# A change to a kernel

A Trainium2 kernel in raw Bass. Each change is traced through the code before it is run; then its result is given, and at the end why.

## The inputs

The reference program's inputs, by name, type and shape:

~~~text
L0_attn_x: float32 [2, 2048, 256]
L0_attn_Wq: float32 [256, 2048]
L0_attn_Wk: float32 [256, 2048]
L0_attn_Wv: float32 [256, 2048]
L0_attn_Wo: float32 [2048, 256]
L0_attn_betas: float32 [1, 16, 1, 128]
L0_ffn_gate_w: float32 [32, 256]
L0_ffn_gate_bias: float32 [32]
L0_ffn_w1: float32 [32, 256, 128]
L0_ffn_w2: float32 [32, 128, 256]
L0_ffn_w3: float32 [32, 256, 128]
L0_ffn_shared_gate: float32 [256, 256]
L0_ffn_shared_up: float32 [256, 256]
L0_ffn_shared_down: float32 [256, 256]
~~~

## The kernel

This version passes the check below. Parts that the changes do not touch are left out, as marked.

~~~python
import math
import concourse.bass as bass
from concourse import mybir
from contextlib import ExitStack
fp32 = mybir.dt.float32
fp32r = mybir.dt.float32r
u32 = mybir.dt.uint32
i32 = mybir.dt.int32
ALU = mybir.AluOpType
ACT = mybir.ActivationFunctionType
AX = mybir.AxisListType
B, S, D = 2, 2048, 256
H, DK = 16, 128
SEG = 64
BLK = 2 * SEG
NBLK = S // BLK
NC = D // 128
HG = 4
NG = H // HG
T = HG * B
ZC = DK + 1
E, F, FS = 32, 128, 256
GR, GE = 4, 8
TOPK = 4
N = B * S
PIECES = H
QR = SEG // PIECES
CAP = 2 * (256 * TOPK // E)
ROW = D + E
# ... lines 30 to 42 left out
def link_on(eng, sem, base, noted=None):
    count = [0]
    def link(ins, alone=False):
# ... lines 46 to 51 left out
def layer(nc, ctx, io, scratch, out):
    def sb(name, shape, dt=fp32):
        return ctx.enter_context(nc.sbuf_tensor(name, shape, dt))
    def sem(name):
        return ctx.enter_context(nc.semaphore(name))
# ... lines 57 to 59 left out
    TG = 2
    NTG = NBLK // TG
    FRONT = 4
    PART = (NBLK - 3) * BLK // 2
    RB = 8
    MB = 4
    FC = FS // 128
    QUARTERS = N // QUART
    YB = 4
    NK = NBLK // YB
    NT = NBLK * NG
# ... lines 71 to 75 left out
    WR, WC = 4, 2
    GO, PLACE = [0, 1, 3, 2], [0, 1, 2, 1]
# ... lines 78 to 84 stand in the diff
            size = math.prod(shape[1:])
# ... lines 86 to 95 left out
        w_hi, w_lo = (first.enter_context(nc.sbuf_tensor(name, [128, NG, 3, NC, HG * DK], fp32r))
                      for name in ("w_hi", "w_lo"))
    shared_place = sb("shared_place", [128, 2 * NG * 3 * NC * HG * DK])
    with ExitStack() as first:
        xt_hi, xt_lo = (first.enter_context(nc.sbuf_tensor(name, [128, NC, 2, BLK], fp32r))
                        for name in ("xt_hi", "xt_lo"))
        step_place = first.enter_context(nc.sbuf_tensor("step_place", [128, STEP_PLACE], fp32))
        att_hi, att_lo = (first.enter_context(
            nc.sbuf_tensor(name, [128, PIECES, 3, B * 2 * MR], fp32r)) for name in ("att_hi", "att_lo"))
        wo = first.enter_context(nc.sbuf_tensor("wo", [128, WR, 2, D], fp32r))
        behind = first.enter_context(nc.sbuf_tensor("behind", [128, CAP + 1 + NP], fp32))
    expert_place = sb("expert_place", [128, 2 * NC * 2 * BLK + STEP_PLACE + 6 * PIECES * B * MR * 2
                                       + 2 * WR * D + CAP + 1 + NP])
# ... lines 109 to 114 stand in the diff
    sil = take([128, FC, TG * B * BLK])
    sh = take([128, FC, TG * B * BLK])
    xt = take([128, 5 * TG, NC, B, BLK])
    acc = take([128, NBLK, B, D])
# ... lines 119 to 127 left out
    first_kept = shared_place[:, NG * 3 * NC * HG * DK + PART:NG * 3 * NC * HG * DK + PART + CAP]
    flat_toks = toks[:, :, :].rearrange("p e c -> p (e c)")
    at = 2 * CAP + 2 * BLK
    mid, mid_kept = flat_toks[0:B * E, 0:at], flat_toks[0:B * E, at:at + CAP]
# ... lines 132 to 140 left out
    w2 = we[:, :, EB * NC * 2 * F:EB * (NC * 2 * F + D)].rearrange("p i (e d) -> p i e d", e=EB)
# ... lines 142 to 148 stand in the diff
    pickv = rows_place[0:B * E, at:at + BLK]
# ... lines 150 to 167 left out
    am = [take([128, 2, HG, DK]), take([128, 1, HG, DK])]
# ... lines 169 to 174 stand in the diff
    x_cols = turned[:, :]
    x1t = turned[:, :].rearrange("p (c b t) -> p c b t", c=NC, b=B)
# ... lines 177 to 179 left out
    at = 2 * NC * 2 * BLK + STEP_PLACE
# ... lines 181 to 184 left out
    wo_fourth = expert_place[:, at:at + WR * D]
# ... lines 186 to 192 stand in the diff
    zero = sb("zero", [128, ZEROS])
# ... lines 194 to 207 left out
    wsum = sb("wsum", [128, 3, B])
    desc = sb("desc", [B * E, BLK])
# ... lines 210 to 213 left out
    yt = expert_place[:, 0:NBLK * B * D].rearrange("p (n b d) -> p n b d", n=NBLK, b=B)
    def bank(name):
        return ctx.enter_context(nc.psum_tensor(name, [128, 512], fp32))
    bank_p = [bank("bank_p0"), bank("bank_p1")]
    bank_a, bank_v = bank("bank_a"), bank("bank_v")
# ... lines 219 to 225 left out
    names = ("w_hi_done w_lo_done bt_arrived bt_exp bt_ready bt_stored "
             "rows_arrived ident_ready "
             "gw_arrived gwt_mm gwt_ready const_ready zero_ready zeroed desc_ready "
             "x_arrived xres_arrived x_normed xt_mm xt_hi_ready xt_lo_ready "
# ... lines 230 to 241 stand in the diff
             "wc_ready y_added out_stored").split()
# ... lines 243 to 248 stand in the diff
    acc_arrived = [sem(f"acc_arrived{k}") for k in range(NK)]
    ROUNDS = CAP // 8
    ROWS = [slice(0, SEG), slice(SEG, BLK)]
    FIRST = [[1, 2, 0]] + [[1, 0, 2]] * (NG - 1)
# ... lines 253 to 260 left out
    GATE_STEPS, PICK_STEP, STATS_STEPS, NEWTONS = 20, 15, 5, 3
    LN_STEPS = STATS_STEPS + 3 * NEWTONS
# ... lines 263 to 279 stand in the diff
        return [t[:, :, PLACE[n % NG], :].rearrange("p a (b s m) -> p b s a m", b=B, s=2)[:, :, seg, :, :]
# ... lines 281 to 283 left out
    def _(sp):
        def load_w(g):
            for m in FIRST[g]:
                if g:
                    sp.wait_ge(w_arrived[m], 16 * g)
                w = io[("Wq", "Wk", "Wv")[m]].rearrange("(c p) n -> p c n", p=128)
                sp.dma_start(w_land[:, g, m, :, :], w[:, :, GO[g] * HG * DK:(GO[g] + 1) * HG * DK]
                             ).then_inc(w_arrived[m], 16)
        def load_betas(n):
            if n:
                sp.wait_ge(s["vb_ready"], 2 * n)
            g = n % NG
# ... lines 296 to 320 stand in the diff
            for q in range(4):
                b, part = divmod(q, 2)
                at = b * S + part * PART
                sp.dma_start(first_picks[q * E:(q + 1) * E, :], scratch["picks"][:, at:at + PART]
                             ).then_inc(s["picks_arrived"], 16)
        def body(blk, first, last):
# ... lines 327 to 329 left out
# ... lines 330 to 342 stand in the diff
# ... lines 343 to 363 left out
# ... lines 364 to 369 stand in the diff
# ... lines 370 to 383 left out
        def load_res(half):
# ... lines 385 to 391 stand in the diff
            for b, g, seg, p in parts():
# ... lines 393 to 409 stand in the diff
            sp.wait_ge(s["pickv_ready"], blk + 1)
            for b in range(B):
                at = b * S + (blk - 1) * BLK
# ... lines 413 to 419 left out
        def load_batch(i):
            e = slice(i * EB, (i + 1) * EB)
            for which, n in enumerate(("w1", "w3")):
                sp.dma_start(w13[:, i, :, :, which, :].rearrange("p e c f -> p (e c) f"),
                             io[n][e].rearrange("e (c p) f -> p (e c) f", p=128)
                             ).then_inc(we_arrived[i], 16)
            sp.dma_start(w2[:, i, :, :], io["w2"][e].rearrange("e p d -> p e d")
                         ).then_inc(we_arrived[i], 16)
        def load_columns(g):
            r = slice(g * TG, (g + 1) * TG)
            sp.dma_start(xt[:, XSLOT[g] * TG:(XSLOT[g] + 1) * TG].rearrange("p n a b c -> p n (a b c)"),
                         scratch["x1t"][r].rearrange("n p d -> p n d")).then_inc(xt_arrived[g], 16)
        def shared_loads():
            sp.wait_ge(s["v_mm"], 2 * (NT - NG + 2))
            for t, n in ((sg, "shared_gate"), (su, "shared_up"), (sd, "shared_down")):
                sp.dma_start(t[:, :, :], io[n].rearrange("(c p) f -> p c f", p=128)
                             ).then_inc(s2["shared_arrived"], 16)
            load_columns(0)
            load_columns(1)
        def more_columns():
            sp.wait_ge(s["v_mm"], 2 * (NT - NG + 3))
            load_columns(2)
# ... lines 442 to 487 stand in the diff
# ... lines 488 to 500 left out
        for half in range(2):
            rows = ROWS[half]
            nc.gpsimd.affine_select(out=mask[rows, :], in_=mask[rows, :], compare_op=ALU.is_ge,
                                    fill=MASKED, base=0, pattern=[[-1, SEG]],
# ... lines 505 to 512 stand in the diff
# ... lines 513 to 527 left out
        nc.gpsimd.memset(first_half[:, :], 0.0).then_inc(s2["id_ready"], 1)
        pool.wait_ge(s2["id_ready"], 2)
        nc.gpsimd.memset(first_half[HALF[0], :], 1.0).then_inc(s2["id_ready"], 1)
        nc.gpsimd.iota(spare[:, :], pattern=[[1, CAP]], base=0, channel_multiplier=0,
# ... lines 532 to 547 stand in the diff
                hi, lo, copy = att_parts(n, seg)
                nc.gpsimd.tensor_tensor(lo, copy, hi.bitcast(fp32), ALU.subtract
                                        ).then_inc(s["att_split"], 1)
        def load_wo(k):
# ... lines 552 to 561 stand in the diff
                n = blk * NG + g
                nxt = not (last and g == NG - 1)
                pool.wait_ge(s["s_max"], n + 1)
                nc.gpsimd.tensor_tensor(sm[:, :, :], sm[:, :, :],
                                        smx[:, :].unsqueeze(2).to_broadcast([128, T, SEG]),
                                        ALU.subtract).then_inc(s["s_shifted"], 1)
                if n >= 2:
# ... lines 569 to 581 stand in the diff
                    for seg in range(2):
                        values_kept(n + 1, seg)
                    for seg in range(2):
# ... lines 585 to 599 stand in the diff
# ... lines 600 to 634 left out
    def _(act):
# ... lines 636 to 682 left out
        def read_out(n, seg):
# ... lines 684 to 693 left out
            ins.then_inc(s["am_ready"], 1)
        def attended(n):
            blk, g = divmod(n, NG)
            half = 2 * blk - (2, 1, 1, 0)[g]
# ... lines 698 to 704 stand in the diff
                got = seg_bank[seg][:, :].rearrange("p (b a m) -> p b a m", b=B, a=PIECES)
# ... lines 706 to 717 stand in the diff
# ... lines 718 to 724 left out
        nc.scalar.activation(gwt[:, :, :], bank_s[:, 0:NC * E], ACT.Copy
# ... lines 726 to 731 stand in the diff
        for i in range(1, 3):
# ... lines 733 to 739 stand in the diff
                n = blk * NG + g
                nxt = not (last and g == NG - 1)
# ... lines 742 to 754 left out
# ... lines 755 to 763 stand in the diff
                if g == 3 and not first:
# ... lines 765 to 783 left out
        def logits_exp(blk):
            act.wait_ge(s["lg_mm"], blk)
            nc.scalar.activation(eg[:, :, :], bank_a[:, 0:B * E], ACT.Exp, scale=-1.0
                                 ).then_inc(s["lg_exp"], 1)
        def side_x1t(blk):
            act.wait_ge(s["x1t_mm"], blk)
            act.wait_ge(s["xt_lo_ready"], min(blk + 2, NBLK))
            if blk > NBLK - 2:
                act.wait_ge(s["x1t_stored"], 16 * (blk - 1))
                act.wait_ge(s["lg_mm"], blk - 1)
            nc.scalar.activation(turned[:, :], bank_a[:, :], ACT.Copy).then_inc(s["x1t_ready"], 1)
        def shared_silu(g, fc):
            act.wait_ge(s2["g_mm"], FC * g + fc + 1)
            if g:
                act.wait_ge(s2["sh_ready"], FC * (g - 1) + fc + 1)
            nc.scalar.activation(sil[:, fc, :], bank_g[fc][:, :], ACT.Silu
# ... lines 800 to 815 stand in the diff
# ... lines 816 to 847 left out
# ... lines 848 to 854 stand in the diff
# ... lines 855 to 914 left out
        def delta(n, seg, more=True):
# ... lines 916 to 956 left out
        def out_add(k, bank=bank_v):
# ... lines 958 to 964 left out
            nc.vector.tensor_tensor(rows, rows, bank[:, 0:D], ALU.add).then_inc(s["out_added"], 1)
        def x1_rows(blk):
            return [x_half[(2 * (blk - 1) + f) % 3] for f in range(2)]
        def x1_stats(blk):
            dve.wait_ge(s["out_added"], 2 * QS * blk if blk < NBLK else SLOTS - QS + 1)
            norm_stats(ln_x1, x1_rows(blk), "ln2_step", (blk - 1) * LN_STEPS)
        def x1_newton(blk, first_round, rounds):
# ... lines 972 to 980 stand in the diff
            return link_on(dve, s["gate_step"], (blk - 1) * GATE_STEPS + before, s["dve_noted"])
# ... lines 982 to 1017 left out
        def gate_picks(blk):
# ... lines 1019 to 1023 left out
# ... lines 1024 to 1035 stand in the diff
            dve.wait_ge(s["pickt_mm"], blk)
# ... lines 1037 to 1063 left out
        done_rounds = [0]
        def earliest(count):
            for _ in range(count):
                first_earliest(done_rounds[0])
                done_rounds[0] += 1
# ... lines 1069 to 1083 left out
        for seg in range(2):
# ... lines 1085 to 1095 left out
        def shared_mul(g, fc):
            dve.wait_ge(s2["sil_ready"], FC * g + fc + 1)
            dve.wait_ge(s2["u_mm"], FC * g + fc + 1)
            if g:
                dve.wait_ge(s2["d_mm"], TG * g)
            nc.vector.tensor_tensor(sh[:, fc, :], sil[:, fc, :], bank_u[fc][:, :], ALU.mult
                                    ).then_inc(s2["sh_ready"], 1)
# ... lines 1103 to 1105 left out
            nc.vector.tensor_tensor(a, a, bank_d[k][:, :], ALU.add).then_inc(s2["acc_ready"], 1)
        link = link_on(dve, s2["top_step"], 0)
        def top8(out, values, r):
            link(nc.vector.max(out[:, 8 * r:8 * r + 8], values))
            link(nc.vector.match_replace(out=values, in_to_replace=out[:, 8 * r:8 * r + 8],
                                         in_values=values, imm_value=-1.0))
        dve.wait_ge(s["const_ready"], 3)
        dve.wait_ge(s["bt_stored"], 32)
        def body(blk, first, last):
            for g in range(NG):
# ... lines 1116 to 1147 left out
                    x1_newton(blk, 2, 1)
# ... lines 1149 to 1155 stand in the diff
                state(n, g, 0)
# ... lines 1157 to 1189 left out
                    x1_newton(blk, 0, 1)
# ... lines 1191 to 1197 stand in the diff
                    state_last(n, g, 1)
                    state(n, g, 1)
        def gate(blk):
# ... lines 1201 to 1205 left out
            gate_picks(blk)
# ... lines 1207 to 1223 stand in the diff
        rows = x_half[(2 * NBLK - 1) % 3]
        nc.vector.tensor_tensor(rows, rows, bank_v[:, 0:D], ALU.add).then_inc(s["out_added"], 1)
        x1_stats(NBLK)
# ... lines 1227 to 1239 stand in the diff
                                        mid_kept[b * E:(b + 1) * E, :])
# ... lines 1241 to 1251 stand in the diff
                shared_mul(2, 0)
# ... lines 1253 to 1320 left out
        for i in range(NP + 3):
# ... lines 1322 to 1333 left out
            if i < NP:
                if i % 2 == 0:
                    same_tokens(i // 2)
# ... lines 1337 to 1344 stand in the diff
# ... lines 1345 to 1363 left out
    def _(pe):
        mm = nc.tensor.matmul
        def x_transposes(bank=bank_a):
# ... lines 1367 to 1461 left out
        def attended_transposes(n):
            for seg in range(2):
                pe.wait_ge(s["att_summed"], 2 * n + seg + 1)
                if seg and n >= 2:
                    pe.wait_ge(s["out_added"], 2 * n - 2)
                out = seg_bank[seg][:, :].rearrange("p (b a j q) -> p b a j q", b=B, j=HG, q=QR)
                t = am[0][:, n % 2] if seg == 0 else am[1][:, 0]
                for j in range(HG):
                    ins = nc.tensor.transpose(out[:, :, :, j, :], t[:, j, :], by_piece[seg][:, :])
                ins.then_inc(s["att_mm"], 1)
        def probability_transposes(n):
            pe.wait_ge(s["p_ready"], n + 1)
            for j in range(HG):
                ins = nc.tensor.transpose(
                    bank_s[:, j * BLK:(j + 1) * BLK],
# ... lines 1477 to 1500 stand in the diff
            for b in range(B):
                for c in range(NC):
                    ins = mm(bank_a[:, b * E:(b + 1) * E], x1t[:, c, b, :], gwt[:, c, :],
                             start=c == 0, stop=c == NC - 1)
            ins.then_inc(s["lg_mm"], 1)
        def pick_transposes(blk):
            pe.wait_ge(s["gate_step"], GATE_STEPS * (blk - 1) + PICK_STEP)
            nc.tensor.transpose(bank_a[0:B * E, 0:BLK], pick[:, :, :].rearrange("p b e -> p (b e)"),
                                ident[:, :]).then_inc(s["pickt_mm"], 1)
# ... lines 1510 to 1527 left out
        for seg in range(2):
# ... lines 1529 to 1537 left out
        def shared_half(g, fc, which):
            w, bank_w, done = ((sg, bank_g, "g_mm"), (su, bank_u, "u_mm"))[which]
            if g:
                pe.wait_ge(s2["sil_ready"] if which == 0 else s2["sh_ready"], FC * (g - 1) + fc + 1)
            x = xt[:, TG * XSLOT[g]:TG * XSLOT[g] + TG]
            for c in range(NC):
                ins = mm(bank_w[fc][:, :], w[:, c, fc * 128:(fc + 1) * 128],
                         x[:, :, c, :, :].rearrange("p n b t -> p n (b t)"),
                         start=c == 0, stop=c == NC - 1)
            ins.then_inc(s2[done], 1)
        def shared_up(g, fc):
            if fc == 0:
                pe.wait_ge(xt_arrived[g], 16)
            for which in range(2):
                shared_half(g, fc, which)
        def shared_down(g):
            pe.wait_ge(s2["sh_ready"], FC * g + FC)
            for k in range(TG):
                if g:
                    pe.wait_ge(s2["acc_ready"], TG * (g - 1) + k + 1)
                for b in range(B):
                    for fc in range(FC):
                        col = (k * B + b) * BLK
                        ins = mm(bank_d[k][:, b * D:(b + 1) * D], sh[:, fc, col:col + BLK],
                                 sd[:, fc, :], start=fc == 0, stop=fc == FC - 1)
                ins.then_inc(s2["d_mm"], 1)
# ... lines 1564 to 1616 left out
        def body(blk, first, last):
            for g in range(NG):
# ... lines 1619 to 1622 left out
                if nxt:
# ... lines 1624 to 1627 left out
                    for h in range(2):
                        pe.wait_ge(s["ksig_ready"], 2 * n + h + 1)
                        project_t(h, gn, 1).then_inc(s["k_mm"], 1)
                        if h == 0 and n >= 3:
                            pe.wait_ge(s["att_summed"], 2 * n)
                            project_out(2 * n - 5)
                else:
                    pe.wait_ge(s["att_summed"], 2 * n)
                    project_out(2 * n - 5)
                    pe.wait_ge(s["ksig_ready"], 2 * n + 2)
                    pe.wait_ge(s2["shared_arrived"], 48)
                    pe.wait_ge(xt_arrived[0], 16)
                    shared_half(0, 0, 0)
                if n:
                    attended_transposes(n - 1)
# ... lines 1643 to 1689 left out
# ... lines 1690 to 1720 stand in the diff
# ... lines 1721 to 1746 left out
def build(nc, args, out):
    io = dict(zip(("x", "Wq", "Wk", "Wv", "Wo", "betas", "gate_w", "gate_bias", "w1", "w2", "w3",
                   "shared_gate", "shared_up", "shared_down"), args))
    scratch = {
        "x1": nc.dram_tensor("x1_rows", (NBLK, 128, B * D), fp32).ap(),
        "x1t": nc.dram_tensor("x1_normed_t", (NBLK, 128, NC * B * BLK), fp32).ap(),
        "rows": nc.dram_tensor("expert_rows", (N + CAP, ROW), fp32).ap(),
        "picks": nc.dram_tensor("picks", (E, N), fp32).ap(),
        "wo": nc.dram_tensor("wo_parts", (128, H, 2, D), fp32r).ap(),
# ... lines 1756 to 1787 left out
~~~

## The check

Each version is built for the chip and then run in the instruction-level simulator with its race detector on. The run must end, and the outputs must be finite and agree with the reference within bounds. A version can fail by a data race, a semaphore race, a deadlock, NaN or inf, wrong values, a read of memory that it has not written, or a refusal by the build. The simulator fills memory that was never written with NaN and refuses most reads of bytes that still belong to an earlier tile.

## Change 1, to the kernel above

~~~diff
--- before.py
+++ after.py
@@ -78,7 +78,6 @@
     MR = HG * QR
     QS = PIECES // WR
     SLOTS = 2 * NBLK * QS
-    MID_THEN = 3
     def carve(region):
         at = [0]
         def take(shape, dt=fp32):
@@ -109,6 +108,9 @@
     w_land = shared_place[:, NG * 3 * NC * HG * DK:].rearrange(
         "p (g m c n) -> p g m c n", g=NG, m=3, c=NC)
     take = carve(shared_place)
+    ACC_LAST = 2 * NC * FS + FC * D + 2 * FC * TG * B * BLK + 5 * TG * NC * B * BLK + (NBLK - YB) * B * D
+    MERGES = ACC_LAST + YB * B * D + E * CAP
+    ROWS_IN = MERGES + MB * 3 * 128 + 4 * D
     sg = take([128, NC, FS])
     su = take([128, NC, FS])
     sd = take([128, FC, D])
@@ -142,7 +144,8 @@
     take = carve(step_place)
     rows_place = sb("rows_place", [128, 3 * D + B * ROW + BLK + 3 * B * E])
     x_half = [rows_place[:, i * D:(i + 1) * D] for i in range(3)]
-    xrow = rows_place[:, 3 * D:3 * D + B * ROW].rearrange("p (b d) -> p b d", b=B)
+    xrow = rows_place[:, 3 * D:3 * D + 2 * D].rearrange("p (f d) -> p f d", f=2)
+    xw = rows_place[:, 5 * D:5 * D + B * E].rearrange("p (b e) -> p b e", b=B)
     gw, betas = rows_place[0:E, 0:D], rows_place[0:H, D:D + DK]
     bt = rows_place[0:H, D + DK:D + 2 * DK], rows_place[0:H, D + 2 * DK:D + 3 * DK]
     at = 3 * D + B * ROW
@@ -169,6 +172,7 @@
     rd = take([128, 2, 2 * HG])
     mask = take([128, SEG])
     ident = sb("ident", [128, 128])
+    by_half = ident[:, :].rearrange("p (g u i) -> p u g i", g=2, u=2 * B)
     by_piece = [take([128, 128]) for i in range(2)]
     turned = sb("turned", [128, NC * B * BLK])
     x_in = turned[:, :].rearrange("p (b d) -> p b d", b=B)
@@ -186,7 +190,15 @@
     wo_more = att_lo[:, :, :, :].rearrange("p a g m -> p (a g m)")
     wo_raw = [wo_land[:, i * WR * D:(i + 1) * WR * D] for i in range(3)] + [
         wo_fourth]
-    wo_parts = [wo[:, :, :, :], wo_more[:, WR * D:3 * WR * D].rearrange("p (i w d) -> p i w d", i=WR, w=2)]
+    def pieces(t):
+        return t.rearrange("p (i w d) -> p i w d", i=WR, w=2)
+    size = 2 * WR * D
+    wo_parts = [wo[:, :, :, :], pieces(wo_more[:, WR * D:3 * WR * D]),
+                pieces(att_hi[:, :, :, :].rearrange("p a g m -> p (a g m)")[:, 0:size]), wo[:, :, :, :]]
+    last_hi, last_lo = (t[:, :, :, :, :].rearrange("p g m c n -> p (g m c n)") for t in (w_hi, w_lo))
+    at = NG * 3 * NC * HG * DK
+    wo_last = [pieces(last_hi[:, at - size:at])] + [
+        pieces(last_lo[:, i - at:i - at + size]) for i in (ACC_LAST, MERGES, ROWS_IN)]
     ln_x, ln_x1 = [{part: sb(f"{part}_{of}", [128, B] + width) for part, width in
                     (("st", [6]), ("mv", [2]), ("v", []), ("rs", []), ("a", []), ("b", []))}
                    for of in ("x", "x1")]
@@ -230,12 +242,12 @@
              "q_mm k_mm v_mm s_mm kt_mm pt_mm numk_mm numq_mm upd_mm av_mm att_mm "
              "q_raw q_parts q_sig k_raw k_parts k_sig v_ready vb_ready vo_ready ksig_ready "
              "s_masked s_max s_shifted s_exp s_inv p_ready pt_ready "
-             "rdk_ready rdq_ready mem3_ready wo_used wo_moved wo_split att_split out_added x_turned dl_ready am_ready mem_ready att_summed att_ready "
+             "rdk_ready rdq_ready mem3_ready wo_used wo_moved wo_split weights_stored att_split out_added x_turned dl_ready am_ready mem_ready att_summed att_ready "
              "x1_normed x1_stored x1t_mm x1t_ready x1t_stored lg_mm lg_exp "
              "row_stored pickt_mm pickv_ready pickv_stored picks_arrived list_step lists_kept ln1_step ln2_step gate_step "
              "dve_noted").split()
     s = {n: sem(n) for n in names}
-    names2 = ("last_row_stored shared_arrived id_ready "
+    names2 = ("last_moved shared_arrived id_ready "
              "top_step sel_mm idx_ready toks_stored toks_arrived ident_kept merge_ready hits_ready "
              "target_step out_idx_ready g_mm u_mm sil_ready sh_ready d_mm acc_ready "
              "added t_mm rt_ready h_mm silu_ready hh_ready ht_mm ht_ready y_mm ys_ready m_mm yo_ready "
@@ -243,6 +255,7 @@
     s2 = {n: sem("p2_" + n) for n in names2}
     w_arrived = [sem(f"w_arrived{m}") for m in range(3)]
     wo_arrived = sem("wo_arrived")
+    wo_landed = [s['bt_stored'], s['bt_stored']]
     we_arrived = [sem(f"we_arrived{i}") for i in range(NB)]
     gathered = [sem(f"gathered{p}") for p in range(NP)]
     xt_arrived = [sem(f"xt_arrived{g}") for g in range(NTG)]
@@ -263,17 +276,11 @@
     def blocks(eng, body):
         for blk in range(NBLK):
             body(blk, blk == 0, blk == NBLK - 1)
-    row_parts = scratch["rows"][0:N, :].rearrange("(b n s f g i) d -> b n g s i f d", b=B, s=2, f=2, g=2, i=MR)
+    row_parts = scratch["rows"][0:N, 0:D].rearrange("(b n s f g i) d -> b n g s i f d", b=B, s=2, f=2, g=2, i=MR)
     def parts():
         return [(b, g, seg, slice(((2 * g + b) * 2 + seg) * MR, ((2 * g + b) * 2 + seg + 1) * MR))
                 for b in range(B) for g in range(2) for seg in range(2)]
-    def store_last(eng, queue, b):
-        o = out.rearrange("b (n s f g i) d -> b n g s i f d", s=2, f=2, g=2, i=MR)
-        for k in range(NBLK - TG, NBLK):
-            eng.wait_ge(s2["acc_ready"], k + 1)
-            for b1, g, seg, p in parts():
-                if b1 == b:
-                    queue.dma_start(o[b, k, g, seg], acc[p, k, :, :]).then_inc(s2["out_stored"], 16)
+    weight_parts = scratch["rows"][0:N, D:ROW].rearrange("(b n p) e -> n p b e", b=B, p=BLK)
     def maps(t, n, h):
         return t[:, 0:2 + n % 2:1 + n % 2, HB * h:HB * h + HB, :, :].rearrange("p s j b t -> p s (j b t)")
     def att_parts(n, seg):
@@ -296,25 +303,31 @@
             sp.dma_start(beta_rows[:, :, :].rearrange("p j d -> p (j d)"),
                          scratch["betas"][HG * GO[g]:HG * GO[g] + HG, :].rearrange("h d -> (h d)").unsqueeze(0)
                          .to_broadcast([128, HG * DK])).then_inc(s["rows_arrived"], 16)
+        def land_wo(c):
+            sp.dma_start(wo_raw[c].rearrange("p (h n) -> p h n", h=WR),
+                         io["Wo"].rearrange("(h p) n -> p h n", p=128)[:, WR * c:WR * (c + 1), :]
+                         ).then_inc(wo_landed[c // 2], 16)
         def store_wo(c):
             sp.wait_ge(s["wo_split"], 2 * c + 2)
-            sp.dma_start(scratch["wo"][:, c * WR:(c + 1) * WR, :, :].bitcast(fp32), wo_parts[c % 2].bitcast(fp32)
+            sp.dma_start(scratch["wo"][:, c * WR:(c + 1) * WR, :, :].bitcast(fp32), wo_parts[c].bitcast(fp32)
                          ).then_inc(s["wo_moved"], 16)
         x_blocks = io["x"].rearrange("b (n p) d -> n p b d", p=BLK)
         sp.dma_start(x_in, x_blocks[0]).then_inc(s["x_arrived"], 16)
         load_w(0)
         sp.dma_start(gw, io["gate_w"]).then_inc(s["gw_arrived"], 16)
-        for c in range(QS):
-            sp.dma_start(wo_raw[c].rearrange("p (h n) -> p h n", h=WR),
-                         io["Wo"].rearrange("(h p) n -> p h n", p=128)[:, WR * c:WR * (c + 1), :]
-                         ).then_inc(s["wo_moved"], 16)
+        sp.wait_ge(s["gw_arrived"], 16)
+        land_wo(0)
+        land_wo(1)
+        load_w(1)
         sp.wait_ge(s["bt_ready"], 2)
         sp.dma_start(scratch["betas"], bt[1]).then_inc(s["bt_stored"], 16)
-        load_w(1)
+        land_wo(2)
+        land_wo(3)
         sp.wait_ge(s["bt_stored"], 16)
         load_betas(0)
         sp.dma_start(gbias[:, :, :], io["gate_bias"].unsqueeze(0).unsqueeze(0)
                      .to_broadcast([128, B, E])).then_inc(s["bt_stored"], 16)
+        store_wo(0)
         def load_picks():
             sp.wait_ge(s["pickv_stored"], 16 * B * (NBLK - 3))
             sp.wait_ge(s["v_mm"], 2 * (NT - NG + 1))
@@ -330,13 +343,12 @@
             load_betas(n + 1)
             if first:
                 load_x(1)
-                for g in range(2, NG):
-                    load_w(g)
-                store_wo(0)
+                load_w(2)
                 store_wo(1)
-                load_res(0)
+                load_w(3)
                 store_wo(2)
                 store_wo(3)
+                load_res(0)
                 zero_part(0)
                 spare = scratch["rows"][N:N + CAP, :].rearrange("n d -> (n d)").rearrange(
                     "(p k m) -> p k m", p=128, k=4)
@@ -364,6 +376,8 @@
             if not first:
                 store_columns(blk)
             load_res(2 * blk + 1)
+            if not first:
+                store_rows(blk)
         def load_x(blk):
             if blk == 1:
                 sp.wait_ge(s["xt_mm"], 1)
@@ -385,7 +399,7 @@
             blk, f = divmod(half, 2)
             if half >= 3:
                 sp.wait_ge(s["x1_normed"], (half - 3) // 2 + 1)
-                sp.wait_ge(s["x1_stored"], 32 * ((half - 3) // 2 + 1))
+                sp.wait_ge(s["x1_stored"], 256 * ((half - 3) // 2 + 1))
             else:
                 sp.wait_ge(s["gwt_mm"], 1)
             x = io["x"].rearrange("b (n s f g i) d -> b n f g s i d", n=NBLK, s=2, f=2, g=2)
@@ -393,17 +407,24 @@
                 sp.dma_start(x_half[half % 3][p, :], x[b, blk, f, g, seg]).then_inc(s["xres_arrived"], 16)
         def at(ap, blk):
             return ap[blk - 1:blk] if isinstance(blk, int) else ap[bass.ds(blk - 1, 1)]
+        def store_half(half):
+            blk, f = divmod(half, 2)
+            x1 = scratch["x1"].rearrange("n (s f g i) (b d) -> n f b g s i d", s=2, f=2, g=2, b=B)
+            for b, g, seg, p in parts():
+                sp.dma_start(x1[blk, f, b, g, seg], x_half[half % 3][p, :]).then_inc(s["x1_stored"], 16)
         def store_x1(blk):
-            sp.wait_ge(s["out_added"], 2 * QS * blk if blk < NBLK else SLOTS - QS + 1)
+            sp.wait_ge(s["out_added"], 2 * QS * blk)
             for f in range(2):
-                sp.dma_start(scratch["x1"][blk - 1][:, f * D:(f + 1) * D],
-                             x_half[(2 * (blk - 1) + f) % 3]).then_inc(s["x1_stored"], 16)
+                store_half(2 * (blk - 1) + f)
         def store_columns(blk):
             sp.wait_ge(s["x1t_ready"], blk)
             sp.dma_start(at(scratch["x1t"], blk).rearrange("n p d -> p (n d)"),
                          turned[:, :]).then_inc(s["x1t_stored"], 16)
         def store_routing(blk):
             sp.wait_ge(s["gate_step"], GATE_STEPS * blk)
+            sp.dma_start(weight_parts[blk - 1], xw).then_inc(s["weights_stored"], 16)
+        def store_rows(blk):
+            sp.wait_ge(s["x1_normed"], blk)
             for b, g, seg, p in parts():
                 sp.dma_start(row_parts[b, blk - 1, g, seg], xrow[p, :, :]).then_inc(s["row_stored"], 16)
         def store_picks(blk):
@@ -442,46 +463,53 @@
             load_columns(3)
         blocks(sp, body)
         sp.wait_ge(s["v_mm"], 2 * NT)
+        sp.wait_ge(s["att_ready"], 2 * NT)
+        for i in range(2):
+            load_batch(i)
+        sp.wait_ge(s["out_added"], SLOTS - QS)
+        store_half(2 * NBLK - 2)
+        load_batch(2)
+        store_routing(NBLK - 1)
+        sp.wait_ge(s["out_added"], SLOTS - QS + 1)
+        store_half(2 * NBLK - 1)
+        for i in range(3, 5):
+            load_batch(i)
+        store_columns(NBLK)
+        sp.wait_ge(s["wo_used"], SLOTS)
         sp.wait_ge(s["lists_kept"], 1)
-        sp.wait_ge(s["x1_stored"], 32 * (NBLK - 1))
+        sp.wait_ge(s["x1_stored"], 256 * NBLK)
         for k in range(NK - 1):
             load_blocks(acc, "x1", k, acc_arrived)
-        sp.wait_ge(s["att_ready"], 2 * NT)
-        for i in range(5):
-            load_batch(i)
-        store_x1(NBLK)
+        store_routing(NBLK)
         for i in range(5, NB):
             load_batch(i)
-        store_columns(NBLK)
         sp.wait_ge(s["x1t_stored"], 16 * NBLK)
-        sp.wait_ge(s["x1_stored"], 32 * NBLK)
         load_blocks(acc, "x1", NK - 1, acc_arrived)
         sp.wait_ge(s2["u_mm"], 4 * FC)
         load_columns(4)
         for g in range(5, NTG):
             sp.wait_ge(s2["added"], 64 * (g - 4))
             load_columns(g)
-        y = scratch["y"][0:N, :].rearrange("(b n s f g i) d -> b f g s i n d", b=B, s=2, f=2, g=2, i=MR)
-        o = out.rearrange("b (n s f g i) d -> b f g s i n d", s=2, f=2, g=2, i=MR)
+        y = scratch["y"][0:N, :].rearrange("(b n p) d -> p n b d", b=B, p=BLK)
+        o = out.rearrange("b (n p) d -> p n b d", p=BLK)
         sp.wait_ge(s2["h_mm"], NP)
         sp.wait_ge(s2["added"], 16 * NP)
-        for k in range(1, NK, 2):
-            n = slice((k - 1) * YB, (k + 1) * YB)
-            for b, g, seg, p in parts():
-                for f in range(2):
-                    sp.dma_start(yt[p, n, f, :], y[b, f, g, seg][:, n, :]).then_inc(acc_arrived[k], 16)
+        for k in range(NK):
+            for b in range(B):
+                sp.dma_start(yt[:, k * YB:(k + 1) * YB, b, :], y[:, k * YB:(k + 1) * YB, b, :]
+                             ).then_inc(acc_arrived[k], 16)
         def store(lo, hi):
-            for b, g, seg, p in parts():
-                for f in range(2):
-                    sp.dma_start(o[b, f, g, seg][:, lo:hi, :], acc[p, lo:hi, f, :]
-                                     ).then_inc(s2["out_stored"], 16)
+            for b in range(B):
+                sp.dma_start(o[:, lo:hi, b, :], acc[:, lo:hi, b, :]).then_inc(s2["out_stored"], 16)
         for k in range(NK - 1):
             sp.wait_ge(s2["y_added"], k + 1)
             store(k * YB, (k + 1) * YB)
         sp.wait_ge(s2["y_added"], NK)
         store((NK - 1) * YB, NBLK - TG)
-        store_last(sp, sp, 0)
-        sp.wait_ge(s2["out_stored"], 16 * (16 * NK + 8 * TG))
+        for k in range(NBLK - TG, NBLK):
+            sp.wait_ge(s2["acc_ready"], k + 1)
+            store(k, k + 1)
+        sp.wait_ge(s2["out_stored"], 16 * B * (NK + TG))
     @block.gpsimd
     def _(pool):
         nc.gpsimd.memset(ident[:, :], 0.0).then_inc(s["ident_ready"], 1)
@@ -505,8 +533,7 @@
                                     channel_multiplier=1).then_inc(s["const_ready"], 1)
         pool.wait_ge(s["const_ready"], 3)
         for b in range(B):
-            nc.gpsimd.iota(desc[b * E:(b + 1) * E, :], pattern=[[-MR, 2], [-S, B], [-SEG, 2], [-1, MR]],
-                           base=N - 2 * MR * b,
+            nc.gpsimd.iota(desc[b * E:(b + 1) * E, :], pattern=[[-1, BLK]], base=N - b * S,
                            channel_multiplier=0, allow_small_or_imprecise_dtypes=True
                            ).then_inc(s["desc_ready"], 1)
         def values_kept(n, seg):
@@ -532,16 +559,24 @@
                        allow_small_or_imprecise_dtypes=True).then_inc(s2["id_ready"], 1)
         pool.wait_ge(s2["id_ready"], 4)
         pool.wait_ge(s["zero_ready"], 2)
+        def wo_high(c):
+            pool.wait_ge(wo_landed[c // 2], 32)
+            pool.wait_ge(s["wo_split"], 2 * c)
+            if c == 3:
+                pool.wait_ge(s["wo_moved"], 16)
+            nc.gpsimd.tensor_copy(wo_parts[c][:, :, 0, :], wo_raw[c].rearrange("p (i d) -> p i d", i=WR)
+                                  ).then_inc(s["wo_split"], 1)
+        def wo_low(c):
+            pool.wait_ge(s["wo_split"], 2 * c + 1)
+            nc.gpsimd.tensor_tensor(wo_parts[c][:, :, 1, :],
+                                    wo_raw[c].rearrange("p (i d) -> p i d", i=WR),
+                                    wo_parts[c][:, :, 0, :].bitcast(fp32), ALU.subtract
+                                    ).then_inc(s["wo_split"], 1)
+        wo_low(0)
         for seg in range(2):
             values_kept(0, seg)
         for seg in range(2):
             values_attended(0, seg)
-        def wo_low(c):
-            pool.wait_ge(s["wo_split"], 2 * c + 1)
-            nc.gpsimd.tensor_tensor(wo_parts[c % 2][:, :, 1, :],
-                                    wo_raw[c].rearrange("p (i d) -> p i d", i=WR),
-                                    wo_parts[c % 2][:, :, 0, :].bitcast(fp32), ALU.subtract
-                                    ).then_inc(s["wo_split"], 1)
         def attended_low(n):
             for seg in range(2):
                 pool.wait_ge(s["att_ready"], 2 * n + seg + 1)
@@ -552,10 +587,13 @@
             if k:
                 pool.wait_ge(s["wo_used"], k)
             else:
-                pool.wait_ge(s["wo_moved"], 32 * QS)
+                pool.wait_ge(s["wo_moved"], 16 * QS)
             pool.dma_start(wo[:, :, :, :], scratch["wo"][:, k % QS * WR:(k % QS + 1) * WR, :, :]
                            ).then_inc(wo_arrived, 16)
-        wo_low(0)
+        def load_last(c):
+            pool.wait_ge(s["v_mm"], 2 * NT)
+            pool.dma_start(wo_last[c], scratch["wo"][:, c * WR:(c + 1) * WR, :, :]
+                           ).then_inc(s2["last_moved"], 16)
         wo_low(1)
         def body(blk, first, last):
             for g in range(NG):
@@ -569,13 +607,17 @@
                     load_wo(2 * n - 4)
                 if n:
                     attended_low(n - 1)
+                if n == 0:
+                    for c in range(2, QS):
+                        wo_high(c)
+                        wo_low(c)
+                if not nxt:
+                    for c in range(QS):
+                        load_last(c)
                 pool.wait_ge(s["s_inv"], 2 * n + 2)
                 nc.gpsimd.tensor_tensor(sm[:, :, :], sm[:, :, :],
                                         sinv[:, :].unsqueeze(2).to_broadcast([128, T, SEG]),
                                         ALU.mult).then_inc(s["p_ready"], 1)
-                if n == 0:
-                    wo_low(2)
-                    wo_low(3)
                 if n >= 2:
                     load_wo(2 * n - 3)
                 if nxt:
@@ -585,15 +627,13 @@
                         values_attended(n + 1, seg)
         blocks(pool, body)
         attended_low(NT - 1)
-        for k in range(SLOTS - QS, SLOTS):
-            load_wo(k)
-        for n in range(NBLK - 2, NBLK):
-            pool.wait_ge(s["gate_step"], GATE_STEPS * (n + 1))
-            for b, g, seg, p in parts():
-                pool.dma_start(row_parts[b, n, g, seg], xrow[p, :, :]
-                               ).then_inc(s2["last_row_stored"], 16)
-        pool.wait_ge(s["row_stored"], 128 * (NBLK - 2))
-        pool.wait_ge(s2["last_row_stored"], 256)
+        pool.wait_ge(s["x1_normed"], NBLK)
+        for b, g, seg, p in parts():
+            pool.dma_start(row_parts[b, NBLK - 1, g, seg], xrow[p, :, :]
+                           ).then_inc(s2["last_moved"], 16)
+        pool.wait_ge(s["row_stored"], 128 * (NBLK - 1))
+        pool.wait_ge(s["weights_stored"], 16 * NBLK)
+        pool.wait_ge(s2["last_moved"], 16 * QS + 128)
         pool.wait_ge(s["zeroed"], 16 * (NBLK + 1))
         pool.wait_ge(s2["top_step"], 4 * ROUNDS + 4)
         pool.dma_start(scratch["toks"], idxf[:, 2, :]).then_inc(s2["toks_stored"], 16)
@@ -698,7 +738,7 @@
             if half >= 0:
                 act.wait_ge(s["wo_used"], QS * (half + 1))
             if n == 0:
-                act.wait_ge(s["wo_moved"], 32 * QS)
+                act.wait_ge(s["wo_moved"], 16 * QS)
             for seg in range(2):
                 act.wait_ge(s["att_mm"], 2 * n + seg + 1)
                 hi, _, copy = att_parts(n, seg)
@@ -706,12 +746,10 @@
                 nc.scalar.activation(hi, got, ACT.Copy)
                 nc.scalar.activation(copy, got, ACT.Copy).then_inc(s["att_ready"], 1)
         def wo_high(c):
-            act.wait_ge(s["wo_moved"], 16 * QS)
+            act.wait_ge(wo_landed[c // 2], 32)
             if c:
                 act.wait_ge(s["wo_split"], 2 * c)
-            if c >= 2:
-                act.wait_ge(s["wo_moved"], 16 * (QS + 2))
-            nc.scalar.activation(wo_parts[c % 2][:, :, 0, :], wo_raw[c].rearrange("p (i d) -> p i d", i=WR),
+            nc.scalar.activation(wo_parts[c][:, :, 0, :], wo_raw[c].rearrange("p (i d) -> p i d", i=WR),
                                  ACT.Copy).then_inc(s["wo_split"], 1)
         split_hi(0, 0)
         xt_hi_part(1)
@@ -726,6 +764,7 @@
                              ).then_inc(s["gwt_ready"], 1)
         for seg in range(2):
             values(0, seg)
+        wo_high(0)
         split_hi(1, 0)
         for h in range(2):
             queries(0, h)
@@ -733,7 +772,6 @@
             split_hi(1, i)
         for h in range(2):
             key_rows(0, h)
-        wo_high(0)
         wo_high(1)
         def body(blk, first, last):
             for g in range(NG):
@@ -755,9 +793,6 @@
                 if nxt:
                     for h in range(2):
                         queries(n + 1, h)
-                if n == 0:
-                    wo_high(2)
-                    wo_high(3)
                 if first and g + 2 < NG:
                     split_hi(g + 2, 1)
                     split_hi(g + 2, 2)
@@ -800,16 +835,17 @@
                                  ).then_inc(s2["sil_ready"], 1)
         blocks(act, body)
         attended(NT - 1)
+        for g, fc in ((0, 1), (1, 0), (1, 1)):
+            shared_silu(g, fc)
+        side_x1t(NBLK)
+        shared_silu(2, 0)
+        logits_exp(NBLK)
+        act.wait_ge(s["wo_used"], SLOTS)
         for part in (0, 2):
             ins = nc.scalar.activation(merge[:, :, part, CAP:128],
                                        ident[:, CAP:128].unsqueeze(1).to_broadcast([128, MB, CAP]),
                                        ACT.Copy)
         ins.then_inc(s2["ident_kept"], 1)
-        for g, fc in ((0, 1), (1, 0), (1, 1)):
-            shared_silu(g, fc)
-        side_x1t(NBLK)
-        shared_silu(2, 0)
-        logits_exp(NBLK)
         for g, fc in ((2, 1), (3, 0), (3, 1)):
             shared_silu(g, fc)
         def columns(p):
@@ -848,7 +884,6 @@
         for g in range(FRONT, NTG):
             for fc in range(FC):
                 shared_silu(g, fc)
-        store_last(act, act, 1)
     @block.vector
     def _(dve):
         def split_lo(g, i):
@@ -972,9 +1007,7 @@
             norm_newton(ln_x1, rounds, "ln2_step",
                         (blk - 1) * LN_STEPS + STATS_STEPS + 3 * first_round)
         def x1_apply(blk):
-            if blk == NBLK:
-                dve.wait_ge(s2["last_row_stored"], 128)
-            elif blk > 1:
+            if blk > 1:
                 dve.wait_ge(s["row_stored"], 128 * (blk - 1))
             norm_apply(ln_x1, xrow, x1_rows(blk), "x1_normed")
         def gate_link(blk, before):
@@ -1024,12 +1057,14 @@
             link(v.tensor_scalar(pick[:, :, :], trp[:, :, 0:E], BIG, None, ALU.is_equal))
         def gate_weights(blk):
             link, v = gate_link(blk, PICK_STEP), nc.vector
+            if blk > 1:
+                dve.wait_ge(s["weights_stored"], 16 * (blk - 1))
             link(v.tensor_tensor(wsel[:, :, :], score[:, :, :], pick[:, :, :], ALU.mult))
             link(v.tensor_reduce(wsum[:, 0, :], wsel[:, :, :], axis=AX.X, op=ALU.add))
             link(v.tensor_scalar_add(wsum[:, 1, :], wsum[:, 0, :], 1e-20))
             link(v.reciprocal(wsum[:, 2, :], wsum[:, 1, :]))
             for b in range(B):
-                ins = v.tensor_scalar(xrow[:, b, D:ROW], wsel[:, b, :], wsum[:, 2, b:b + 1], 2.0,
+                ins = v.tensor_scalar(xw[:, b, :], wsel[:, b, :], wsum[:, 2, b:b + 1], 2.0,
                                       ALU.mult, ALU.mult)
             link(ins)
         def picks(blk):
@@ -1149,7 +1184,7 @@
                 if first and g == 0:
                     split_lo(1, 2)
                 if last:
-                    earliest((1, 1, 0, 0)[g])
+                    earliest((1, 1, 0, 2)[g])
                 state_last(n, g, 0)
                 if nxt:
                     sigma_k(n + 1, 1)
@@ -1191,7 +1226,7 @@
                 if g == 2 and blk > 1:
                     picks(blk - 1)
                 if last:
-                    earliest((0, 2, 1, 1)[g])
+                    earliest((0, 2, 1, 3)[g])
                 if g == 2 and not last:
                     xt_lo_part(blk + 2)
                 if nxt:
@@ -1207,17 +1242,9 @@
             gate_weights(blk)
         blocks(dve, body)
         attended(NT - 1)
+        shared_mul(0, 0)
         out_add(SLOTS - QS - 1, bank_o)
         gate(NBLK - 1)
-        shared_mul(0, 0)
-        earliest(ROUNDS + 1)
-        dve.wait_ge(s["list_step"], 2 * ROUNDS)
-        for q in range(4):
-            b, part = divmod(q, 2)
-            ins = nc.vector.tensor_copy(mid[b * E:(b + 1) * E, part * CAP:(part + 1) * CAP],
-                                        first_kept[q * E:(q + 1) * E, :])
-        ins.then_inc(s["lists_kept"], 1)
-        picks(NBLK - 1)
         shared_mul(0, 1)
         dve.wait_ge(s["wo_used"], SLOTS)
         dve.wait_ge(s["xres_arrived"], 128 * 2 * NBLK)
@@ -1227,13 +1254,19 @@
         x1_newton(NBLK, 0, NEWTONS)
         x1_apply(NBLK)
         shared_mul(1, 0)
+        earliest(2 * ROUNDS - done_rounds[0])
+        dve.wait_ge(s["list_step"], 2 * ROUNDS)
+        for q in range(4):
+            b, part = divmod(q, 2)
+            ins = nc.vector.tensor_copy(mid[b * E:(b + 1) * E, part * CAP:(part + 1) * CAP],
+                                        first_kept[q * E:(q + 1) * E, :])
+        ins.then_inc(s["lists_kept"], 1)
+        picks(NBLK - 1)
         dve.wait_ge(s["pickv_ready"], NBLK)
         dve.wait_ge(s["lists_kept"], 1)
-        for r in range(MID_THEN):
-            top8(mid_kept, mid, r)
         gate(NBLK)
         shared_mul(1, 1)
-        for r in range(MID_THEN, ROUNDS):
+        for r in range(ROUNDS):
             top8(mid_kept, mid, r)
         for b in range(B):
             ins = nc.vector.tensor_copy(last_picks[:, b * CAP:(b + 1) * CAP],
@@ -1241,11 +1274,11 @@
         link(ins)
         picks(NBLK)
         dve.wait_ge(s["pickv_ready"], NBLK + 1)
-        for k in range(NK - 1):
-            dve.wait_ge(acc_arrived[k], 16)
         for r in range(ROUNDS):
             top8(sel, last_picks, r)
             if r == 0:
+                for k in range(NK - 1):
+                    dve.wait_ge(acc_arrived[k], 16)
                 for k in range(TG):
                     shared_add(0, k)
             if r == 4:
@@ -1337,8 +1370,7 @@
                 else:
                     targets(i // 2)
         def sum_add(k):
-            dve.wait_ge(acc_arrived[k], 16)
-            dve.wait_ge(acc_arrived[k // 2 * 2 + 1], 16 + 16 * 16)
+            dve.wait_ge(acc_arrived[k], 16 + 16 * B)
             dve.wait_ge(s2["acc_ready"], min((k + 1) * YB, NBLK - TG))
             a = acc[:, k * YB:(k + 1) * YB, :, :].rearrange("p n b d -> p (n b d)")
             y = yt[:, k * YB:(k + 1) * YB, :, :].rearrange("p n b d -> p (n b d)")
@@ -1477,24 +1509,27 @@
                     sm[:, j * B:j * B + B, :].rearrange("p b t -> p (b t)"), ident[:, :])
             ins.then_inc(s["pt_mm"], 1)
         def project_out(k, bank=bank_v, start=True, stop=True):
+            place, arrived, count = ((wo, wo_arrived, 16 * (k + 1)) if k < SLOTS - QS else
+                                     (wo_last[k % QS], s2["last_moved"], 16 * QS))
             half, quarter = divmod(k, QS)
             g = slice(half % 2, half % 2 + 2)
             if quarter == 0:
                 pe.wait_ge(s["att_split"], 4 * (half + 1))
-            pe.wait_ge(wo_arrived, 16 * (k + 1))
+            pe.wait_ge(arrived, count)
             for i in range(WR):
                 a = quarter * WR + i
                 for which, (x, w) in enumerate(((att_hi, 0), (att_hi, 1), (att_lo, 0))):
-                    ins = mm(bank[:, 0:D], x[:, a, g, :].rearrange("p g m -> p (g m)"), wo[:, i, w, :],
+                    ins = mm(bank[:, 0:D], x[:, a, g, :].rearrange("p g m -> p (g m)"), place[:, i, w, :],
                              start=start and i == 0 and which == 0,
                              stop=stop and i == WR - 1 and which == 2)
             ins.then_inc(s["wo_used"], 1)
         def x1_transposes(blk):
             pe.wait_ge(s["x1_normed"], blk)
+            to = bank_a[:, :].rearrange("p (c u f x) -> p c f u x", c=NC, u=2 * B, f=2)
             for c in range(NC):
-                for b in range(B):
-                    ins = nc.tensor.transpose(bank_a[:, (c * B + b) * BLK:(c * B + b + 1) * BLK],
-                                              xrow[:, b, c * 128:(c + 1) * 128], ident[:, :])
+                for f in range(2):
+                    ins = nc.tensor.transpose(to[:, c, f, :, :], xrow[:, f, c * 128:(c + 1) * 128],
+                                              by_half)
             ins.then_inc(s["x1t_mm"], 1)
         def logits(blk):
             pe.wait_ge(s["x1t_ready"], blk)
@@ -1690,31 +1725,29 @@
                 if nxt:
                     scores(n + 1, False)
         blocks(pe, body)
+        shared_half(0, 1, 0)
+        attended_transposes(NT - 1)
         k = SLOTS - QS
         project_out(k - 1, bank_o)
-        attended_transposes(NT - 1)
-        shared_half(0, 1, 0)
         shared_half(0, 1, 1)
-        pe.wait_ge(s["att_ready"], 2 * NT)
-        project_out(k, bank_v, True, False)
         pe.wait_ge(xt_arrived[1], 16)
         shared_half(1, 0, 0)
-        project_out(k + 1, bank_v, False, False)
+        pe.wait_ge(s["att_ready"], 2 * NT)
+        for i in range(QS):
+            project_out(k + i, bank_v, i == 0, i == QS - 1)
+        shared_half(1, 0, 1)
         pick_transposes(NBLK - 1)
-        shared_half(1, 0, 1)
-        project_out(k + 2, bank_v, False, False)
         shared_half(1, 1, 0)
-        project_out(k + 3, bank_v, False, True)
-        shared_half(1, 1, 1)
         pe.wait_ge(s["out_added"], k + 1)
-        shared_down(0)
         pe.wait_ge(s["pickv_ready"], NBLK)
         x1_transposes(NBLK)
         pe.wait_ge(xt_arrived[2], 16)
+        shared_half(1, 1, 1)
         shared_half(2, 0, 0)
         logits(NBLK)
         shared_half(2, 0, 1)
         shared_half(2, 1, 0)
+        shared_down(0)
         pe.wait_ge(s["lg_exp"], NBLK)
         pick_transposes(NBLK)
         shared_half(2, 1, 1)
~~~

### Trace

1. The hunks, in order.
- `MID_THEN` is deleted. `ACC_LAST`, `MERGES` and `ROWS_IN` are offsets into `shared_place`. `xrow` becomes two D-wide rows, and `xw` is new in `rows_place`. `by_half` is a view of `ident`.
- `wo_parts` has four places; `wo_last` has four places in `w_hi`/`w_lo`.
- Semaphores: `weights_stored` and `last_moved` are new, `last_row_stored` goes, and `wo_landed = [s['bt_stored'], s['bt_stored']]`.
- `row_parts` is narrowed to 0:D, `weight_parts` covers D:ROW, and `store_last` goes.
- SP: `land_wo`, a new prologue order, `store_half`, `store_rows`, a new tail.
- Pool: a new `desc` iota, `wo_high` for chunks 2 and 3, `load_last`, tail row stores.
- ACT: `wo_high` only for chunks 0 and 1; `ident_kept` moves later.
- DVE: waits in `x1_apply` and `gate_weights`, `earliest` counts, the tail order, `sum_add`.
- PE: `project_out` picks a place, `x1_transposes` uses `by_half`, the tail order.

2. `xrow` and `xw` sizes. The old region is 3D up to 3D + B*ROW = 768 + 576 = 1344. The new `xrow` is 768 to 1280, and `xw` is 1280 to 1280 + 64 = 1344. It fits exactly, below `at`.

3. `by_half` on PE. `p (g u i) -> p u g i` with g=2, u=4 gives i=16. MR = HG*QR = 4*4 = 16, which agrees. It permutes identity columns, and the output view `c u f x` has u=4, f=2, so x = 512/(2*4*2) = 32 = g*i. Output [p, u, x] has 128 columns against 128 in `by_half`. Row p is ((2g+b)*2+seg)*16+i, so ident index (g, u=(b,s), i) is sent to column (b, s, f, g, i), which is plain token order inside a batch. `desc` becomes a plain `[-1, BLK]` ramp, consistent with that.

4. `wo_parts` extents. Each has size 2*WR*D = 2048 columns. `wo_more` is `att_lo` flattened: 16*3*64 = 3072, with the slice 1024:3072. `att_hi` 0:2048 also fits. Chunk 3 reuses `wo`, which held chunk 0. Is it overwritten before `store_wo(0)` finishes? `wo_high(3)` on Pool has `pool.wait_ge(s["wo_moved"], 16)`. The stores leave in order 0, 1, 2, 3, but several may be in flight. `store_wo(3)` and `store_wo(2)` need `wo_split` of 8 and 6, so before `wo_high(3)` runs only 0, 1 and 2 could have raised the count. Increments from store 1 could in principle meet a wait for 16 meant for store 0, because the Trainium skill's DMA page says completion is not FIFO per issuing engine. That is a second weak wait.

5. `wo_landed`. The line is `wo_landed = [s['bt_stored'], s['bt_stored']]`, so both entries are one semaphore, and it already counts other transfers. Every printed increment of `bt_stored` on SP, in issue order:
- `land_wo(0)`: +16.
- `land_wo(1)`: +16.
- The store `scratch["betas"] <- bt[1]`: +16.
- `land_wo(2)`: +16.
- `land_wo(3)`: +16.
- After a wait, the `gbias` load: +16.
The total is 96.

6. The waits on it:
- SP `sp.wait_ge(s["bt_stored"], 16)`, then `load_betas(0)`, which reads `scratch["betas"]`.
- DVE `dve.wait_ge(s["bt_stored"], 32)` ahead of its blocks, formerly the sum of the betas store and `gbias`.
- ACT `wo_high(0)` and `wo_high(1)`: `act.wait_ge(wo_landed[c // 2], 32)`.
- Pool `wo_high(2)` and `wo_high(3)`: `pool.wait_ge(wo_landed[1], 32)`.

7. Does the SP wait for 16 mean the betas store? Between `land_wo(0)` and the wait five DMAs on this semaphore are issued with nothing drained: SP waits only on `gw_arrived` (before them) and on `bt_ready`. The count can reach 16 from `land_wo(0)` alone, or from partial engine increments of several. The Trainium skill's DMA page warns of exactly this: DMAs in flight that share a semaphore fill each other's count. In the earlier code the betas store was the only increment before the wait, so 16 was exact; here it is not. `load_betas(0)` may then read `scratch["betas"]` before the store has landed.

8. Does anything else order that read? `load_betas(0)` has `if n:` in front of its wait, so for n=0 there is none, and `load_w(1)` waits only on `w_arrived`. No printed line closes it.

9. The same question for ACT. `wo_high(0)` at 32 should mean chunks 0 and 1. The betas store plus `land_wo(0)`, or `land_wo(2)` plus one other, also gives 32. Chunk 0 in `wo_raw[0]` may be unlanded when `wo_high(0)` reads it.

10. For Pool, `wo_high(2)` at 32 is met by chunks 0 and 1 alone. Nothing printed makes chunks 2 and 3 landed: `wo_split` at 4 says only that chunks 0 and 1 are split. So the wait for 32 does not show that `wo_raw[2]` and `wo_raw[3]` have landed. DVE's 32 likewise no longer covers `gbias`.

11. The remaining places, briefly. `x1_stored` counts 16 DMAs per block at 16 each: 8 parts times 2 halves = 256, which agrees with `256 * ...`. `row_stored` has 8 stores per block = 128; NBLK-1 blocks come from SP and the last from Pool, counted in `last_moved` as 16*QS + 128.

12. `project_out` for k >= 124 waits `last_moved` for 16*QS = 64. The Pool row stores on that semaphore follow `x1_normed` at NBLK, which follows `wo_used` at SLOTS, so they come after those waits are met; that closes. `wo_last` lies in `w_hi`/`w_lo`, and `load_last` waits `v_mm` at 2*NT.

13. `sum_add` needs 16 + 16*B on `acc_arrived[k]`: one load plus B loads of y per k, which agrees. `out_stored` is B*(NK + TG) at 16: NK stores of B each plus TG more, which agrees.

14. Weighing. The shared `bt_stored` is reached at the very start, on every schedule: the waits for 16 and 32 can each be met by different increments. A detector of ambiguous waits meets the SP wait before the unordered read of `scratch["betas"]` or `wo_raw` that follows from it. A data race on those bytes is the second candidate. Wrong values would appear only on an unlucky timing. The forecast is a semaphore race.

Verdict before the run: it fails with a semaphore race (chance of passing: 3 in 100).

### Result

The version failed with a semaphore race.

~~~text
SemaphoreRace: SP (I-71) waits for semaphore $105 bt_stored >= 16, which can be met by SP (I-58) (incremented it to 16) and also by SP (I-69) (incremented it to 80): on hardware the wait may pass after either.
~~~

## Trying a fix

Steps 5 to 7 found it: `wo_landed` aliases `bt_stored`, so `land_wo` DMAs (I-58 to 16, I-69 to 80) can meet SP's wait. Disjoint, ordered counts are needed. Step 4's weak `wo_moved` wait is mended, and `shared_down(0)`, moved behind waits that need it, returns.

~~~diff
--- before.py
+++ after.py
@@ -256,5 +256,5 @@
     w_arrived = [sem(f"w_arrived{m}") for m in range(3)]
     wo_arrived = sem("wo_arrived")
-    wo_landed = [s['bt_stored'], s['bt_stored']]
+    wo_landed = [s["wo_moved"], s["weights_stored"]]
     we_arrived = [sem(f"we_arrived{i}") for i in range(NB)]
     gathered = [sem(f"gathered{p}") for p in range(NP)]
@@ -310,4 +310,6 @@
         def store_wo(c):
             sp.wait_ge(s["wo_split"], 2 * c + 2)
+            if c == 1:
+                sp.wait_ge(s["wo_moved"], 48)
             sp.dma_start(scratch["wo"][:, c * WR:(c + 1) * WR, :, :].bitcast(fp32), wo_parts[c].bitcast(fp32)
                          ).then_inc(s["wo_moved"], 16)
@@ -564,5 +566,5 @@
             pool.wait_ge(s["wo_split"], 2 * c)
             if c == 3:
-                pool.wait_ge(s["wo_moved"], 16)
+                pool.wait_ge(s["wo_moved"], 48)
             nc.gpsimd.tensor_copy(wo_parts[c][:, :, 0, :], wo_raw[c].rearrange("p (i d) -> p i d", i=WR)
                                   ).then_inc(s["wo_split"], 1)
@@ -588,5 +590,5 @@
                 pool.wait_ge(s["wo_used"], k)
             else:
-                pool.wait_ge(s["wo_moved"], 16 * QS)
+                pool.wait_ge(s["wo_moved"], 16 * (QS + 2))
             pool.dma_start(wo[:, :, :, :], scratch["wo"][:, k % QS * WR:(k % QS + 1) * WR, :, :]
                            ).then_inc(wo_arrived, 16)
@@ -633,5 +635,5 @@
                            ).then_inc(s2["last_moved"], 16)
         pool.wait_ge(s["row_stored"], 128 * (NBLK - 1))
-        pool.wait_ge(s["weights_stored"], 16 * NBLK)
+        pool.wait_ge(s["weights_stored"], 32 + 16 * NBLK)
         pool.wait_ge(s2["last_moved"], 16 * QS + 128)
         pool.wait_ge(s["zeroed"], 16 * (NBLK + 1))
@@ -739,5 +741,5 @@
                 act.wait_ge(s["wo_used"], QS * (half + 1))
             if n == 0:
-                act.wait_ge(s["wo_moved"], 16 * QS)
+                act.wait_ge(s["wo_moved"], 16 * (QS + 2))
             for seg in range(2):
                 act.wait_ge(s["att_mm"], 2 * n + seg + 1)
@@ -1059,5 +1061,5 @@
             link, v = gate_link(blk, PICK_STEP), nc.vector
             if blk > 1:
-                dve.wait_ge(s["weights_stored"], 16 * (blk - 1))
+                dve.wait_ge(s["weights_stored"], 32 + 16 * (blk - 1))
             link(v.tensor_tensor(wsel[:, :, :], score[:, :, :], pick[:, :, :], ALU.mult))
             link(v.tensor_reduce(wsum[:, 0, :], wsel[:, :, :], axis=AX.X, op=ALU.add))
@@ -1740,4 +1742,5 @@
         shared_half(1, 1, 0)
         pe.wait_ge(s["out_added"], k + 1)
+        shared_down(0)
         pe.wait_ge(s["pickv_ready"], NBLK)
         x1_transposes(NBLK)
@@ -1748,5 +1751,4 @@
         shared_half(2, 0, 1)
         shared_half(2, 1, 0)
-        shared_down(0)
         pe.wait_ge(s["lg_exp"], NBLK)
         pick_transposes(NBLK)
~~~

`wo_moved` counts chunks 0 and 1 to 32, then store 0 to 48, then all stores to 96. `weights_stored` counts chunks 2 and 3 to 32 before any routing store. `bt_stored` keeps 16 and 32, and no semaphore is added. `shared_half(2, 0, 1)` needs `sh_ready` 3, which needs `d_mm` 2, so `shared_down(0)` must come earlier. A missed count offset or an overlap in left-out lines remains the risk. Chance of passing: 76 in 100.

The patched version deadlocked.

~~~text
DeadlockException: Deadlock detected!
simulate(): machine quiescent with 42 timeline(s) still parked — deadlock:
  core 0 I-1115: parked on SemWait { wait: SyncWait { sync_type: semaphore, id: 163, ant_name: Some("att_ready"), wait_mode: sem_ge_imm, wait_value: Some(128), wait_reg: None }, receive_overhead_ns: 0 }
  core 0 I-13026: parked on SemWait { wait: SyncWait { sync_type: semaphore, id: 152, ant_name: Some("wo_used"), wait_mode: sem_ge_imm, wait_value: Some(124), wait_reg: None }, receive_overhead_ns: 11 }
  core 0 I-27771: parked on DeviceAcquire { device: Engine { engine: PE, component: WAIT_STAGE }, role: OTHER, parts: DeviceParts { mask: 65535, mode: 0 } }
  core 0 I-27771: parked on SemWait { wait: SyncWait { sync_type: semaphore, id: 157, ant_name: Some("out_added"), wait_mode: sem_ge_imm, wait_value: Some(124), wait_reg: None }, receive_overhead_ns: 29 }
[cut]
~~~

### A second try, on top of the first

The first fault is gone, and a deadlock that it hid now shows. The message is cut. I-27771, on PE, waits for `out_added` 124: in `attended_transposes(NT - 1)`, segment 1 asks for `2 * n - 2`, and n is 63. DVE supplies the 124th by `out_add(SLOTS - QS - 1, bank_o)`, which likely is the wait for `wo_used` 124, I-13026. PE raises that in `project_out(k - 1, bank_o)`, with k - 1 = 123, and the change put this call behind the transposes. I-1115 waits for `att_ready` 128, as SP's and Pool's code does; ACT raises it only after those transposes. A repair can let PE issue slot 123 before the transposes. Swapping the two calls restores that order and keeps `shared_half(0, 1, 0)` in front.

~~~diff
--- before.py
+++ after.py
@@ -1729,7 +1729,7 @@
         blocks(pe, body)
         shared_half(0, 1, 0)
-        attended_transposes(NT - 1)
         k = SLOTS - QS
         project_out(k - 1, bank_o)
+        attended_transposes(NT - 1)
         shared_half(0, 1, 1)
         pe.wait_ge(xt_arrived[1], 16)
~~~

`project_out` of slot 123 needs only earlier work, so `wo_used` reaches 124, DVE raises `out_added` to 124, and the transposes, `att_ready` 128 and the last four slots follow. Traced onward through the printed tails, `shared_down(0)` precedes every wait that needs `d_mm` 2, and `gate(NBLK)` needs only routing store 15. The risk is a further hidden fault: the reordered lists, an overlap with the early expert loads, or a bank shared through left-out lines. Chance of passing: 72 in 100.

The patched version passed the check.

The passing run bears out the semaphore split and the PE swap, not each hunk alone: `if c == 1:` and the moved `shared_down(0)` had no run of their own; no chip ran it. The patch cures both faults, giving up overlap of stores 0 and 1 and two PE reorderings. "likely" guesses I-13026: ACT's `attended(NT - 1)` also waits for `wo_used` 124, and the wait inside `out_add` stands in left-out lines. "needs only routing store 15" is false: `weights_stored` 272 counts fifteen stores and two loads.

## Why change 1 failed

The message reports an ambiguous wait, and the rule behind it is in the Trainium skill's DMA page: DMAs in flight on one semaphore fill each other's count, and completion is not FIFO per issuing engine. Before the change the betas store stood alone on `bt_stored` in front of `sp.wait_ge(s["bt_stored"], 16)`, and `gbias` was issued only after it.

The cure keeps the landings off `bt_stored`. A semaphore may be shared where each later increment is ordered after the wait, or after the increments that the wait counted. The patch shares `wo_moved` and `weights_stored` in that way.

The second fault has its own rule: an engine runs its waits in program order, so a call must not stand behind a wait that needs that call's result. Before the change `project_out(k - 1, bank_o)` stood ahead of `attended_transposes(NT - 1)`.

A chip would be exposed to the first fault too: `load_betas(0)` has no other printed wait and may read `scratch["betas"]` before the store lands (not run).

The trace in hindsight. The forecast was right, and steps 5 to 7 decided it: the list of increments up to 80 and the wait for 16 match the message.

Step 7 is false in "SP waits only on `gw_arrived` (before them) and on `bt_ready`": `load_w(1)` also waits `w_arrived[m]` for 16, three times. Those waits drain nothing on `bt_stored`, so the finding stands.

Step 1 lists PE's tail order as changed, but no later step follows it, so the trace missed the deadlock that the first fault hid. It also missed a second cycle, which no run reported: change 1 put `shared_down(0)` behind `shared_half(2, 0, 1)`, whose wait for `sh_ready` 3 needs `shared_mul(1, 0)` and so `d_mm` 2, which only `shared_down(0)` raises. The first try removed it.

No run tests steps 9 and 10 alone, but the patched version removes those doubts: chunks 0 and 1 land on `wo_moved`, chunks 2 and 3 on `weights_stored`. No run reported step 4's second weak wait; in the patched version it asks for 48, and store 1 waits for store 0. Step 13's one load per k rests on the left-out `load_blocks`.

To carry over. When a DMA is moved onto an existing semaphore, list every increment that can be in flight before each wait on it, and check that the wait's value can be reached only by the transfers it is meant for. When calls in an engine's queue are reordered, follow each wait to the call that supplies it, and check that this call is not queued behind the wait.
